# A change to a kernel

A Trainium2 kernel in raw Bass. Each change is traced through the code before it is run; then its result is given, and at the end why.

## The inputs

From the reference program:

~~~python
kernel_name = 'mk_adaln_attn_ffn_d1_seqx_r8_0cfcb1'
~~~

The reference program's inputs, by name, type and shape:

~~~text
x: float32 [8, 128, 128]
cond_1024: float32 [8, 128]
L0_cond_Wx: float32 [128, 128]
L0_cond_Wh: float32 [128, 128]
L0_cond_b: float32 [128]
L0_attn_latent_w: float32 [128, 36]
L0_attn_latent_b: float32 [36]
L0_attn_Wd_w: float32 [16, 128, 36]
L0_attn_Wd_b: float32 [16, 36]
L0_attn_out_w: float32 [576, 128]
L0_attn_out_b: float32 [128]
L0_cond2_conv_b: float32 [128]
L0_cond2_Wp: float32 [128, 128]
L0_cond2_bp: float32 [128]
L0_cond2_Ws: float32 [128, 64]
L0_cond2_bs: float32 [64]
L0_cond2_A_log: float32 [64]
L0_cond2_dt_log: float32 [64]
L0_cond2_Wo: float32 [64, 128]
L0_cond2_bo: float32 [128]
L0_ffn_Wqkv: float32 [6, 128, 3072]
L0_ffn_q_scale: float32 [6, 64]
L0_ffn_k_scale: float32 [6, 64]
L0_ffn_Wo: float32 [6, 1024, 128]
L0_ffn_ln_g: float32 [6, 128]
L0_ffn_ln_b: float32 [6, 128]
L0_ffn_W1: float32 [6, 128, 682]
L0_ffn_b1: float32 [6, 682]
L0_ffn_W2: float32 [6, 341, 128]
L0_ffn_b2: float32 [6, 128]
~~~

## The kernel

This version passes the check below. Parts that the changes do not touch are left out, as marked.

~~~python
from contextlib import ExitStack
import concourse.bass as bass
import numpy as np
from concourse import mybir
ALU = mybir.AluOpType
ACT = mybir.ActivationFunctionType
AX_X = mybir.AxisListType.X
F32 = mybir.dt.float32
BF16 = mybir.dt.bfloat16
F32R = mybir.dt.float32r
I32 = mybir.dt.int32
P = 128
NB = 8
T = 128
D = 128
MASKED = -1e30
AH, AL = 16, 36
ODD = 64
SN = 64
DEPTH, FH, FD, WIN = 6, 16, 64, 32
INNER = FH * FD
FI = 341
FI_CUTS = [(0, 128), (128, 256), (256, FI)]
HALF = FD // 2
UNITS = DEPTH * NB
PV_CUTS = [(0, 6), (6, 11), (11, 16)]
BANK = 512
TANH_CLAMP = 7.99881172180175781
SMALL_SQ = float(np.float32(0.0004) * np.float32(0.0004))
TANH_N = (-2.76076847742355e-16, 2.00018790482477e-13, -8.60467152213735e-11, 5.12229709037114e-08,
          1.48572235717979e-05, 6.37261928875436e-04, 4.89352455891786e-03)
TANH_Q = (1.19825839466702e-06, 1.18534705686654e-04, 2.26843463243900e-03, 4.89352518554385e-03)
BLOCKS = (TANH_N[0:4], TANH_N[3:7], TANH_Q)
CLEAR = ((0, 0, 0), (0, 2, 5), (0, 3, 8))
UPPER = -4096
REST_BANKS_H, REST_BANKS_X = (2, 3), (4, 6)
SUM_BANKS_X = REST_BANKS_H
OWN_BANKS = (5, 7)
Q_TERMS = 7
OFFSET = 12.0
UNROLL = 4
RING = 4
def constants():
    half = np.arange(0, FD, 2, dtype=np.float32)
# ... lines 45 to 49 left out
    scale = (base[None, :] ** power[:, None]).astype(np.float32)
# ... lines 51 to 58 left out
    return {
# ... lines 60 to 63 left out
        "masks": np.stack([np.tile(causal, (1, 4)), np.tile(window, (1, 4))], 1).astype(np.float32),
    }
def parts_of(c, mask):
    c = np.float32(c)
    upper = (c.view(np.int32) & np.int32(mask)).view(np.float32)
    return float(upper), float(c - upper)
def heads_of(tile, n, d=FD):
    return tile.rearrange("p (h d) -> p h d", d=d)
def program(nc, A, out):
    ctx = ExitStack()
    with ctx:
        def sb(name, shape, dt=F32):
            return ctx.enter_context(nc.sbuf_tensor(name, shape, dt))
        def sem(name):
            return ctx.enter_context(nc.semaphore(name))
        bank = ctx.enter_context(nc.psum_tensor("bank", [P, 8, BANK], F32))
        eye = sb("eye", [P, P])
# ... lines 81 to 88 left out
        wh = sb("wh", [D, D])
# ... lines 90 to 120 left out
        X = sb("X", [P, NB, D])
        with nc.sbuf_tensor("diag_h", [P, 2, NB, D], F32R) as diag_h, nc.sbuf_tensor(
# ... lines 123 to 169 left out
        part = sb("part", [P, 2, NB])
        own_at = [0, 0]
        def own(which, *shape):
            size, at = int(np.prod(shape)), own_at[which]
            own_at[which] = at + size
            flat = bank[:, OWN_BANKS[which], at:at + size]
            if len(shape) == 1:
                return flat
            names = "abc"[:len(shape)]
            return flat.rearrange("p (%s) -> p %s" % (" ".join(names), " ".join(names)),
                                  **dict(zip(names[1:], shape[1:])))
        pre = own(0, NB)
        offset = sb("offset", [P, 2])
        offset16 = sb("offset16", [1, D + BANK], BF16)
        signs = sb("signs", [P, 2])
# ... lines 185 to 206 left out
        diag = [tile[:] for tile in diag_tiles]
        tri = [tile[:] for tile in (qT, kT)]
# ... lines 209 to 212 left out
        adds = [qkv_w[:, n, :].rearrange("p (n i c) -> p n i c", n=NB, c=3) for n in range(2)]
        bias_at = [tile[:, :, D - 1, 2] for tile in adds]
        chain = [qkv_w[:, n, :].rearrange("p (n i) -> p n i", n=NB) for n in range(2)]
        ring = nc.dram_tensor('diag_ring', (RING, P, 2, NB, D), F32, kind='Internal').ap()
# ... lines 217 to 235 left out
        split_h = sem("split_h")
        x_split = sem("x_split")
        guess_placed = sem("guess_placed_h")
        minus_placed = [sem("minus_placed_h%d" % half) for half in range(2)]
        diag_upper_h = sem("diag_upper_h")
        diag_lower_h = [sem("diag_lower_h%d" % half) for half in range(2)]
# ... lines 242 to 248 left out
        x_scanned = sem("x_scanned")
# ... lines 250 to 253 left out
        sum_ready = [sem("sum_h"), sem("sum_x")]
# ... lines 255 to 258 left out
        diff_ready = sem("diff_h")
        rest_ready = [sem("rest_h"), sem("rest_x")]
        rest_placed = [sem("rest_placed_h"), sem("rest_placed_x")]
# ... lines 262 to 335 left out
        LAYER_LOADS = 7 * 16
        IN_CONST, IN_ATT, IN_GATE = 8 * 16, 11 * 16, 8 * 16
        block = ctx.enter_context(nc.Block())
        def slots(eng, units, stages, slot):
            def run(i):
                slot(i, i % 2, *(0 <= i - n < units for n in range(stages)), i < units - 1)
            for i in range(4):
                run(i)
            with eng.Fori(2, units // 2 - 1) as pair:
                slot(2 * pair, 0, *[True] * stages, True)
                slot(2 * pair + 1, 1, *[True] * stages, True)
            for i in range(units - 2, units + stages - 1):
                run(i)
        def value(eng, x):
            return x if isinstance(x, int) else eng.snap(x)
        def place(eng, unit):
            return value(eng, unit % NB), value(eng, unit // NB), value(eng, (unit // NB) % 2)
        def one(tile, n):
            return tile[:, n] if isinstance(n, int) else tile[:, bass.ds(n, 1)].rearrange(
                "p a n -> p (a n)")
        def column(name):
            return A[name].rearrange("(p a) -> p a", a=1)
        def over_rows(ap, n):
            return ap.rearrange("(a n) -> a n", a=1).to_broadcast([P, n])
# ... lines 360 to 398 left out
                def row(name):
                    return A[name][bass.ds(layer, 1)]
# ... lines 401 to 410 left out
            def send_diagonals_x(step, slot):
                for d in range(2):
                    src = x_part[d][:, step, :] if isinstance(step, int) else x_part[d][:, bass.ds(step, 1), :].rearrange(
                        "p a n -> p (a n)")
                    dst = bass.AP(ring.tensor, (slot * P * 2 + d) * NB * D, [[2 * NB * D + 1, P], [D, NB], [1, 1]])
                    sp.dma_start(dst, src.unsqueeze(2), allow_slow_non_contiguous=True).then_inc(diag_x_sent, 16)
            def bring_diagonals_x(slot, half):
                rows = slice(4 * half, 4 * half + 4)
                sp.dma_start(diag[1][:, :, rows, :].bitcast(F32), ring[slot][:, :, rows, :]).then_inc(diag_x_ready[half], 16)
            def clear_ring(slot):
                for d in range(2):
                    sp.dma_start(ring[slot][:, d], o_fin[:]).then_inc(ring_clear, 16)
# ... lines 423 to 462 left out
        def _(pool):
# ... lines 464 to 470 left out
            pool.memset(signs[:, 0:1], 1.0)
            pool.memset(signs[:, 1:2], -1.0).then_inc(rnn_const, 1)
            pool.wait_ge(rnn_const, 1)
            for block_, series in enumerate(BLOCKS):
                if block_ != 1:
                    pool.memset(f_add[:, :, block_, 0:1], series[0])
                for r in range(3):
# ... lines 478 to 481 left out
                    pool.memset(rest_seq[:, 3 * block_ + r::9, 3:4], c_low)
            pool.memset(guess_x[:, :, 0:1], OFFSET).then_inc(rnn_const, 1)
            pool.memset(wd[:], 0.0)
            pool.memset(latw[:], 0.0)
# ... lines 486 to 507 left out
            def triangle(n, src, half, done):
                rows = slice(4 * half, 4 * half + 4)
                pool.tensor_tensor(tri[n][:, rows, :], upto[:].unsqueeze(1).to_broadcast([P, 4, D]),
                                   src[:, rows].unsqueeze(2).to_broadcast([P, 4, D]), ALU.mult).then_inc(done, 1)
            def place_sums_x(half, count):
                rows = slice(4 * half, 4 * half + 4)
                src = guess_x[:, rows, 1:]
                pool.wait_ge(guessed, count)
                pool.tensor_tensor(adds[1][:, rows, :, 1], src,
                                   offset[:, 0:1].unsqueeze(2).to_broadcast([P, 4, D]), ALU.add)
                pool.tensor_scalar(adds[1][:, rows, 0:D - 1, 2], src[:, :, 0:D - 1], -1.0, OFFSET, ALU.mult, ALU.add).then_inc(
                    sum_placed[1], 1)
            def diagonal(n, d, half, values, done):
                rows = slice(4 * half, 4 * half + 4)
                pool.tensor_tensor(diag[n][:, d, rows, :], eye[:].unsqueeze(1).to_broadcast([P, 4, D]),
                                   values.unsqueeze(2).to_broadcast([P, 4, D]), ALU.mult).then_inc(done, 1)
            def minus_h(count):
                pool.wait_ge(guess_placed, count)
                pool.tensor_tensor(adds[0][:, 0:4, 0:D - 1, 2], adds[0][:, 0:4, 0:D - 1, 1],
                                   signs[:, 1:2].unsqueeze(2).to_broadcast([P, 4, D - 1]), ALU.mult).then_inc(minus_placed[0], 1)
            def at_step(m):
                return xT[:, bass.ds(m, 1), :].rearrange("p a n -> p (a n)")
            pool.wait_ge(in_x, 64)
            pool.tensor_scalar(minus_eye, eye[:], -1.0, None, ALU.mult).then_inc(rnn_const, 1)
            pool.wait_ge(xT_sb, 2)
            for half in range(2):
# ... lines 534 to 538 left out
            with pool.Fori(0, T) as t:
                this, two = value(pool, t + 1), value(pool, 2 * t)
                counts = [value(pool, two + n) for n in (1, 2, 3, 4)]
                pool.wait_ge(h_static, this)
                triangle(0, h_now[:], 1, tri_h_second)
                pool.wait_ge(split_h, this)
                diagonal(0, 0, 0, part[:, 0, 0:4], diag_upper_h)
                diagonal(0, 1, 0, part[:, 1, 0:4], diag_lower_h[0])
                diagonal(0, 0, 1, part[:, 0, 4:8], diag_upper_h)
                pool.tensor_copy(hT[:, bass.ds(t, 1), :].rearrange("p a n -> p (a n)"), h_now[:]).then_inc(h_ready, 1)
                minus_h(counts[0])
                later = at_step(value(pool, t + 2))
                for half in range(2):
                    pool.wait_ge(sum_ready[1], counts[2 + half])
                    triangle(1, later, half, tri_x)
                pool.wait_ge(x_scanned, this)
                place_sums_x(0, counts[2])
                place_sums_x(1, counts[3])
# ... lines 557 to 560 left out
            pool.tensor_tensor(x_tok[:], x_tok[:], outb[:].unsqueeze(1).to_broadcast([P, NB, D]),
                               ALU.add).then_inc(pool_up, 1)
            def keep(i, par, new, mid, old, ahead):
                if mid:
                    pool.wait_ge(a_x1, value(pool, i))
                    pool.tensor_copy(one(X1, value(pool, i - 1)), x1s[:, 1 - par, :]).then_inc(a_kept, 1)
            slots(pool, NB, 3, keep)
            def slot(i, par, new, score, mid, old, ahead):
                def link(ins, semaphore, count):
                    ins.then_inc(semaphore, 1)
                    pool.wait_ge(semaphore, count)
                i = value(pool, i)
                def chunk(c):
# ... lines 574 to 576 left out
                    o, c_, s_ = (r.rearrange("p (h s d) -> p h s d", s=2, d=HALF)
                                 for r in (qk[:, c, :], rot_c[:, c % 2, :], rot_s[:, c % 2, :]))
                    pool.tensor_tensor(o, c_, s_[:, :, ::-1, :], ALU.add).then_inc(rot_sum, 1)
                    heads_summed = value(pool, four + (c + 1))
                    pool.wait_ge(pool_up, 1)
# ... lines 582 to 589 left out
                def norm():
                    half = place(pool, i - 2)[2]
                    pool.wait_ge(var_ready, i - 1)
                    link(pool.tensor_tensor(rstd[:, 0:1], mv[:, 1:2], eps[:], ALU.add), ln_link, i - 1)
                    pool.tensor_tensor(rstd[:, 1:2], rstd[:, 0:1], halfs[:, 0:1], ALU.pow).then_inc(rstd_ready, 1)
                    pool.tensor_tensor(xmb[:, par, :], xm[:, par, :], one(b2, half), ALU.add).then_inc(xmb_ready, 1)
                if new:
                    twelve = value(pool, 12 * i)
# ... lines 598 to 603 left out
        @block.scalar
        def _(act):
            act.wait_ge(xT_pe, 2)
            act.copy(xT[:, 0:T, 4:8].rearrange("c t b -> c b t"), heads_of(bank[:, 1, :], 4, T)).then_inc(xT_sb, 1)
            act.wait_ge(bp_pe, 1)
            act.activation(bpc[:], bank[:, 3, 0:1], ACT.Identity, bias=bp[:], scale=1.0).then_inc(bpc_ready, 1)
            def lower_h():
                for n in range(4, 8):
                    ins = act.activation(diag[0][:, 1, n, :], eye[:], ACT.Copy, scale=part[:, 1, n:n + 1])
                ins.then_inc(diag_lower_h[1], 1)
            def triangle_mid():
                for n in (2, 3):
                    ins = act.activation(tri[0][:, n, :], upto[:], ACT.Copy, scale=h_now[:, n:n + 1])
                ins.then_inc(tri_h_mid, 1)
            def take_sums_x(half, count):
                sums_ = bank[:, SUM_BANKS_X[half], :]
                act.wait_ge(sum_ready[1], count)
                act.activation(guess_x[:, 4 * half:4 * half + 4, 1:], sums_.rearrange("p (n k) -> p n k", k=D),
                               ACT.Identity, bias=offset[:, 1:2], scale=1.0).then_inc(guessed, 1)
                act.activation(bank[:, REST_BANKS_X[half], :], sums_, ACT.Identity, bias=offset[:, 0:1],
                               scale=-1.0).then_inc(less_guess, 1)
            def place_guess_h(half, count):
                act.wait_ge(sum_ready[0], count)
                act.activation(adds[0][:, 4 * half:4 * half + 4, :, 1], bank[:, half, :].rearrange("p (n k) -> p n k", k=D),
                               ACT.Identity, bias=offset[:, 0:1], scale=1.0).then_inc(guess_placed, 1)
            def less_guess_of_h():
                act.activation(bank[:, REST_BANKS_H[1], :], bank[:, 1, :], ACT.Identity, bias=offset[:, 1:2],
                               scale=-1.0).then_inc(less_guess_h, 1)
            def place_minus_h():
                act.activation(adds[0][:, 4:8, 0:D - 1, 2],
                               bank[:, 1, :].rearrange("p (n k) -> p n k", k=D)[:, :, 0:D - 1], ACT.Identity,
                               bias=offset[:, 1:2], scale=-1.0).then_inc(minus_placed[1], 1)
            def place_rests_x(half, count):
                act.wait_ge(rest_ready[1], count)
                act.copy(adds[1][:, 4 * half:4 * half + 4, :, 0],
                         bank[:, REST_BANKS_X[half], :].rearrange("p (n i) -> p n i", i=D)).then_inc(rest_placed[1], 1)
            def place_rests_h(half, count):
                act.wait_ge(rest_ready[0], count)
                for m in range(2):
                    rows = slice(4 * half + 2 * m, 4 * half + 2 * m + 2)
                    act.copy(adds[0][:, rows, :, 0],
                             bank[:, REST_BANKS_H[half], 2 * m * D:2 * m * D + 2 * D].rearrange(
                                 "p (n i) -> p n i", i=D)).then_inc(rest_placed[0], 1)
            act.wait_ge(in_x, 64)
            act.wait_ge(rnn_const, 2)
# ... lines 649 to 654 left out
            with act.Fori(0, T) as t:
                this, two = value(act, t + 1), value(act, 2 * t)
                counts = [value(act, two + n) for n in (1, 2, 3, 4)]
                act.wait_ge(h_static, this)
                triangle_mid()
                act.wait_ge(less_guess, counts[1])
                place_guess_h(0, counts[0])
                place_guess_h(1, counts[1])
                less_guess_of_h()
                act.wait_ge(split_h, this)
                lower_h()
                place_rests_h(0, counts[0])
                place_minus_h()
                place_rests_h(1, counts[1])
                act.wait_ge(sum_placed[1], counts[1])
                act.wait_ge(rest_placed[1], counts[1])
                take_sums_x(0, counts[2])
                take_sums_x(1, counts[3])
                act.wait_ge(x_scanned, this)
                place_rests_x(0, counts[2])
                place_rests_x(1, counts[3])
            def latent(i, par, new, mid, old, ahead):
# ... lines 677 to 679 left out
                def exp(n, sub):
                    act.wait_ge(a_sub, sub)
                    act.activation(prob[:, 1024 * n:1024 * n + 1024], prob[:, 1024 * n:1024 * n + 1024], ACT.Exp,
                                   scale=float(D // AH) ** -0.5).then_inc(a_exp, 1)
                def probs(c):
                    act.wait_ge(a_pT, four + (c - 3))
                    act.copy(probT[:, 4 * c:4 * c + 4, :], heads_of(bank[:, 4 + c % 2, :], 4, T)).then_inc(a_pTe, 1)
                if new:
                    act.wait_ge(a_kv, i + 1)
                    act.activation(kvT[:, par, :], bank[0:ODD + AL, 7, 0:T], ACT.Identity, bias=latb[:],
                                   scale=1.0).then_inc(a_kvT, 1)
                if mid:
                    exp(1, two)
# ... lines 693 to 706 left out
                if old:
# ... lines 708 to 711 left out
                    act.activation(one(gate_c, b), bank[SN:2 * SN, 0, 0:T], ACT.Tanh, bias=bpc[SN:2 * SN, :],
                                   scale=1.0).then_inc(g_pre, 1)
                if mid:
                    act.wait_ge(a_zT, two - 1)
# ... lines 716 to 724 left out
            act.wait_ge(g_a, 1)
            act.activation(gate_e[:], gate_e[:], ACT.Exp, scale=-1.0).then_inc(g_a, 1)
            act.wait_ge(g_a, 2)
            act.activation(gate_e[:], gate_e[:], ACT.Ln, bias=1.0).then_inc(g_a, 1)
            def bring(unit, par):
                act.wait_ge(x_ready, unit + 1)
                act.copy(xs[:, par, :], one(X, place(act, unit)[0])).then_inc(xs_ready, 1)
            def shifted(unit, par):
                act.wait_ge(xT_ready, unit + 1)
                act.copy(xsT[0:64, par, :], bank[0:64, 4, 0:T])
                act.copy(xsT[64:128, par, 1:T], bank[64:128, 4, 0:T - 1]).then_inc(xsT_ready, 1)
# ... lines 736 to 739 left out
                def square(c):
                    act.wait_ge(qkv_ready, value(act, 6 * i) + (c + 1))
                    if c >= 2 or score:
                        act.wait_ge(ss_ready, four + (c - 1))
                    act.activation(sq[:, c % 2, :], bank[:, c % 2, :], ACT.Square).then_inc(sq_ready, 1)
                def values(c):
                    act.wait_ge(qkv_ready, value(act, 6 * i) + (c + 5))
                    if mid:
                        act.wait_ge(pv_ready, 3 * i - 3)
                    act.copy(v_aug[:, par, 8 * c:8 * c + 8, 0:FD], heads_of(bank[:, c, :], 8)).then_inc(v_ready, 1)
                def exp(n, sub):
                    act.wait_ge(s_sub, sub)
                    act.activation(prob[:, 1024 * n:1024 * n + 1024], prob[:, 1024 * n:1024 * n + 1024], ACT.Exp,
                                   scale=8.0).then_inc(s_exp, 1)
                def probs(c):
                    act.wait_ge(pT_ready, four + (c - 7))
                    act.copy(probT[:, 4 * c:4 * c + 4, :], heads_of(bank[:, 4 + c % 2, :], 4, T)).then_inc(pT_copied, 1)
                def turned(c):
                    act.wait_ge(qkT_ready, four + (c - 3))
                    dst = (qT, kT)[c % 2]
                    h = 4 * (c // 2)
                    act.copy(dst[:, h:h + 4, :], heads_of(bank[:, 4 + c % 2, :], 4, T)).then_inc(qkT_copied, 1)
# ... lines 762 to 813 left out
            shifted(0, 0)
            act.copy(warm[:], eye[:, 0:2]).then_inc(warm_ready, 1)
            act.wait_ge(warm_ready, 1)
            slots(act, UNITS, 4, slot)
        @block.vector
        def _(dve):
# ... lines 820 to 837 left out
            count = [0]
            def step(ins):
                count[0] += 1
                ins.then_inc(rnn_op, 1)
                return count[0]
            def after(n):
                dve.wait_ge(rnn_op, n)
            def upper(dst, src):
                return step(dve.tensor_scalar(dst.bitcast(I32), src.bitcast(I32), UPPER, None, ALU.bitwise_and))
            def tt(dst, a, b, op):
                return step(dve.tensor_tensor(dst, a, b, op))
            def open_step(this):
                dve.wait_ge(h_made, this)
                dve.tensor_copy(h_now[:], h_own).then_inc(h_static, 1)
                dve.tensor_tensor(tri[0][:, 0:2, :], upto[:].unsqueeze(1).to_broadcast([P, 2, D]),
                                  h_own[:, 0:2].unsqueeze(2).to_broadcast([P, 2, D]), ALU.mult).then_inc(tri_h_first, 1)
                n_u = upper(part[:, 0, :], h_own)
                after(n_u)
                dve.tensor_tensor(part[:, 1, :], h_own, part[:, 0, :], ALU.subtract).then_inc(split_h, 1)
            def difference_h(half, count):
                sums_ = bank[:, half, :].rearrange("p (n k) -> p n k", k=D)
                dst = bank[:, REST_BANKS_H[half], :].rearrange("p (n k) -> p n k", k=D)
                placed = adds[0][:, 4 * half:4 * half + 4, :, 1]
                dve.wait_ge(guess_placed, count)
                dve.tensor_scalar(dst[:, :, 0:1], sums_[:, :, 0:1], -1.0, OFFSET, ALU.mult, ALU.add)
                dve.scalar_tensor_tensor(out=dst[:, :, 1:], in0=sums_[:, :, 0:D - 1], scalar=-OFFSET, in1=placed[:, :, 1:],
                                         op0=ALU.add, op1=ALU.subtract).then_inc(diff_ready, 1)
            def fold(n, a, b):
                return dve.tensor_reduce((pre, bias_at[0])[n][:, a:b], chain[n][:, a:b, :], AX_X, ALU.add)
            def placed_x(halves):
                dve.wait_ge(rest_placed[1], halves)
                dve.wait_ge(sum_placed[1], halves)
            def products(dst, a, b):
                return tt(dst, a.unsqueeze(3).to_broadcast([P, a.shape[1], 2, 2]),
                          b.unsqueeze(2).to_broadcast([P, a.shape[1], 2, 2]), ALU.mult)
            def tanh():
# ... lines 874 to 936 left out
                dve.tensor_tensor_scan(
                    q_trace.rearrange("p n k -> p (n k)"), q_keep.rearrange("p n k -> p (n k)"),
                    q_seq[:].rearrange("p n k -> p (n k)"), 0.0, ALU.mult, ALU.add).then_inc(h_made, 1)
            dve.wait_ge(rnn_const, 2)
            dve.wait_ge(in_x, 64)
            dve.wait_ge(in_rnn, 48)
            for n, w in enumerate((wh, wx)):
                w_upper = w_tmp[:, n, :]
                after(upper(w_upper, w[:]))
                dve.tensor_copy(w_part[:, n, 0], w_upper)
                dve.tensor_tensor(w_part[:, n, 1], w[:], w_upper, ALU.subtract).then_inc(w_split, 1)
            dve.wait_ge(xT_sb, 2)
            after(upper(x_part[0], xT[:, 0:T, :]))
            dve.tensor_tensor(x_part[1], xT[:, 0:T, :], x_part[0], ALU.subtract).then_inc(x_split, 1)
            dve.tensor_copy(bias_at[1], rnn_b[:].to_broadcast([P, NB])).then_inc(x_split, 1)
            open_step(1)
            with dve.Fori(0, T // UNROLL) as turn:
                count[0] = 0
                dve.sem_clear(rnn_op)
                for u in range(UNROLL):
                    t = UNROLL * turn + u
                    this, two = value(dve, t + 1), value(dve, 2 * t)
                    counts = [value(dve, two + n) for n in (1, 2, 3, 4)]
                    quarters = [value(dve, 4 * t + n) for n in (1, 2, 3, 4)]
                    def placed_h(m):
                        dve.wait_ge(rest_placed[0], quarters[m])
                        if m % 2 == 0:
                            dve.wait_ge(minus_placed[m // 2], this)
                    placed_x(counts[0])
                    n_x = step(fold(1, 0, 4))
                    difference_h(0, counts[0])
                    placed_x(counts[1])
                    fold(1, 4, 8).then_inc(x_scanned, 1)
                    after(n_x)
                    for m in range(4):
                        placed_h(m)
                        if m == 2:
                            dve.wait_ge(x_scanned, this)
                        n_h = step(fold(0, 2 * m, 2 * m + 2))
                    after(n_h)
                    tanh()
                    open_step(value(dve, t + 2))
            def maxima(n, ready, done_max, done_sub, count):
                scores = bank[:, 2:4, :].rearrange("p a (h t) -> p (a h) t", t=T)
                dve.wait_ge(ready, count + 1)
                dve.tensor_reduce(mx[:, n, :], scores, AX_X, ALU.max).then_inc(done_max, 1)
                dve.wait_ge(done_max, count + 1)
                dve.tensor_tensor(prob[:, 1024 * n:1024 * n + 1024].rearrange("p (h t) -> p h t", t=T), scores,
                                  mx[:, n, :].unsqueeze(2).to_broadcast([P, 8, T]), ALU.subtract).then_inc(done_sub, 1)
            def latent(i, par, new, mid, old, ahead):
                i = value(dve, i)
                if new:
                    for c in (0, 1):
                        dve.wait_ge(a_q, 2 * i + (c + 1))
                        dve.tensor_tensor(qT[0:ODD + AL, 4 * c:4 * c + 4, :], heads_of(bank[0:ODD + AL, c, :], 4, T),
                                          wdb[:, 4 * c:4 * c + 4].unsqueeze(2).to_broadcast([ODD + AL, 4, T]),
                                          ALU.add).then_inc(a_qT, 1)
                    maxima(0, a_s, a_mx, a_sub, 2 * i)
                if mid:
# ... lines 996 to 1006 left out
                if mid:
                    j = value(dve, i - 1)
                    dve.wait_ge(a_o, i)
                    if not (isinstance(i, int) and i < 3):
                        dve.wait_ge(a_kept, i - 2)
                    dve.tensor_tensor(x1s[:, 1 - par, :], bank[:, 6, 0:D], one(x_tok, j), ALU.add).then_inc(a_x1, 1)
            dve.wait_ge(in_att, IN_ATT)
            dve.wait_ge(pool_up, 3)
            slots(dve, NB, 3, latent)
            last = [0]
            def link(ins):
                last[0] += 1
                ins.then_inc(g_v, 1)
                dve.wait_ge(g_v, last[0])
# ... lines 1021 to 1039 left out
            def slot(i, par, new, score, mid, old, ahead):
# ... lines 1041 to 1045 left out
                def rotate(c):
                    head = heads_of(bank[:, c % 2, :], 8)
                    dve.wait_ge(sq_ready, four + (c + 1))
                    if c >= 2 or score:
                        dve.wait_ge(rot_sum, twelve + (3 * c - 5))
                    for n, dst in ((0, rot_c), (1, rot_s)):
                        table = rope_l[:, bass.ds(layer, 1), 2 * (c % 2) + n, :]
                        ins = dve.tensor_tensor(heads_of(dst[:, c % 2, :], 8), head, table.to_broadcast([P, 8, FD]),
                                                ALU.mult)
                    ins.then_inc(rot_ready, 1)
                    dve.tensor_reduce(ss[:, c, :], heads_of(sq[:, c % 2, :], 8), AX_X, ALU.add).then_inc(ss_ready, 1)
                def normalise(c):
                    a, b = PV_CUTS[c]
                    o = bank[:, 6 + c % 2, 0:(b - a) * (FD + 1)].rearrange("p (h d) -> p h d", d=FD + 1)
                    rd = rden[:, a:b]
                    three = 3 * i + (c - 5)
                    dve.wait_ge(pv_ready, three)
                    dve.reciprocal(rd, o[:, :, FD]).then_inc(pv_den, 1)
                    dve.wait_ge(pv_den, three)
                    dve.tensor_tensor(heads_of(att[:, a * FD:b * FD], b - a), o[:, :, 0:FD],
                                      rd.unsqueeze(2).to_broadcast([P, b - a, FD]), ALU.mult).then_inc(att_ready, 1)
# ... lines 1067 to 1081 left out
                if old:
# ... lines 1083 to 1085 left out
                    dve.wait_ge(hg_ready, count)
                    dve.tensor_tensor(gate_in[:], bank[:, 7, 0:FI], bias[:, FI:2 * FI], ALU.add).then_inc(gate_ready, 1)
                    dve.wait_ge(hg_ready, count + 1)
                    dve.tensor_tensor(bank[:, 6, 0:FI], bank[:, 6, 0:FI], bias[:, 0:FI], ALU.add).then_inc(val_ready, 1)
                if old:
                    dve.wait_ge(val_ready, i - 2)
                    dve.wait_ge(gelu_ready, i - 2)
                    dve.tensor_tensor(hg[:], bank[:, 6, 0:FI], gate_g[:], ALU.mult).then_inc(mul_ready, 1)
                if mid:
                    mine = xm[:, par, :]
                    dve.wait_ge(o_ready, i - 1)
                    dve.tensor_tensor(mine, bank[:, 6, 0:D], one(X, place(dve, i - 2)[0]), ALU.add).then_inc(xm_ready, 1)
                    dve.wait_ge(sh_ready, i - 1)
                    dve.bn_stats(stats[:, 0, :], mine[:, 0:64])
# ... lines 1100 to 1104 left out
                if old:
                    dve.wait_ge(y_ready, i - 2)
                    dve.wait_ge(xmb_ready, i - 2)
                    dve.tensor_tensor(one(X, batch_k), bank[:, 7, 0:D], xmb[:, 1 - par, :], ALU.add).then_inc(x_ready, 1)
                if mid:
                    dve.wait_ge(rstd_ready, i - 1)
# ... lines 1111 to 1115 left out
            dve.wait_ge(x_ready, NB + UNITS)
            dve.tensor_tensor(o_fin[:], X[:], X1[:], ALU.add).then_inc(fin_ready, 1)
        @block.tensor
        def _(pe):
            pe.wait_ge(in_x, 64)
            for half in range(2):
                for b in range(4):
                    ins = pe.transpose(bank[:, half, b * T:(b + 1) * T], x_tok[:, 4 * half + b, :], eye[:])
                ins.then_inc(xT_pe, 1)
            pe.transpose(bank[:, 2, 0:NB], cond[:], eye[0:NB, 0:NB]).then_inc(cond_pe, 1)
            pe.wait_ge(in_const, IN_CONST)
            pe.matmul(bank[:, 3, 0:1], wp[:], conv_b[:], start=True, stop=True).then_inc(bp_pe, 1)
            def times(dst, n, w, d, a, b):
                return pe.matmul(dst, w_part[:, n, w], diag[n][:, d, a:b, :].rearrange("p n k -> p (n k)"),
                                 start=False, stop=True, skip_group_check=True)
            def sums_x(half, count):
                pe.wait_ge(tri_x, count)
                pe.matmul(bank[:, SUM_BANKS_X[half], :], wx[:], tri[1][:, 4 * half:4 * half + 4, :].rearrange("p n k -> p (n k)"),
                          start=True, stop=True).then_inc(sum_ready[1], 1)
            def offset_h():
                for half in range(2):
                    pe.matmul(bank[:, half, :], offset16[:, 0:D], offset16[:, D:], start=True, stop=True,
                              skip_group_check=True)
            def sums_h(half, a, b):
                return pe.matmul(bank[:, half, (a - 4 * half) * D:(b - 4 * half) * D], wh[:],
                                 tri[0][:, a:b, :].rearrange("p n k -> p (n k)"), start=False, stop=True,
                                 skip_group_check=True)
            def rests_x(half, count, landed):
                a, b = 4 * half, 4 * half + 4
                at = bank[:, REST_BANKS_X[half], :]
                rows = at.rearrange("p (n k) -> p n k", k=D)
                pe.wait_ge(guessed, count)
                pe.wait_ge(less_guess, count)
                pe.matmul(rows, eye[:], guess_x[:, a:b, 0:D], start=False, stop=True, skip_group_check=True)
                pe.wait_ge(diag_x_ready[half], landed)
                for d in range(2):
                    for w in range(2):
                        ins = times(at, 1, w, d, a, b)
                ins.then_inc(rest_ready[1], 1)
# ... lines 1155 to 1160 left out
                ins = pe.matmul(bank[:, bnk, :], eye[:], x_tok[:, 0:4, :].rearrange("p n k -> p (n k)"), start=True, stop=True)
            ins.then_inc(banks_begun, 1)
            sums_x(0, 1)
            sums_x(1, 2)
            rests_x(0, 1, 16)
            rests_x(1, 2, 16)
            offset_h()
            with pe.Fori(0, T) as t:
                this, two = value(pe, t + 1), value(pe, 2 * t)
                counts = [value(pe, two + n) for n in (1, 2, 3, 4)]
                landed = value(pe, 16 * t + 32)
                quarters = [value(pe, 4 * t + n) for n in (2, 4)]
                pe.wait_ge(tri_h_first, this)
                sums_h(0, 0, 2)
                pe.wait_ge(tri_h_mid, this)
                sums_h(0, 2, 4).then_inc(sum_ready[0], 1)
                pe.wait_ge(tri_h_second, this)
                sums_h(1, 4, 8).then_inc(sum_ready[0], 1)
                for half in range(2):
                    if half == 0:
                        pe.wait_ge(diff_ready, this)
                    else:
                        pe.wait_ge(guess_placed, counts[1])
                        pe.wait_ge(less_guess_h, this)
                        pe.matmul(bank[:, REST_BANKS_H[1], :].rearrange("p (n k) -> p n k", k=D)[:, :, 1:], eye[:],
                                  adds[0][:, 4:8, 0:D - 1, 1], start=False, stop=True, skip_group_check=True)
                    for d, made, count in ((0, diag_upper_h, counts[half]), (1, diag_lower_h[half], this)):
                        pe.wait_ge(made, count)
                        for w in range(2):
                            ins = times(bank[:, REST_BANKS_H[half], :], 0, w, d, 4 * half, 4 * half + 4)
                    ins.then_inc(rest_ready[0], 1)
                for half in range(2):
                    pe.wait_ge(rest_placed[0], quarters[half])
                    sums_x(half, counts[2 + half])
                for half in range(2):
                    rests_x(half, counts[2 + half], landed)
                pe.wait_ge(minus_placed[1], this)
                offset_h()
            def transposed(dst, src, cols, n, done):
                for m in range(n):
                    ins = pe.transpose(dst[:, m * T:(m + 1) * T], src[:, cols + m * P:cols + (m + 1) * P], eye[:])
                ins.then_inc(done, 1)
            def prob_block(h):
                return 1024 * (h // 8) + 512 * (h % 2) + P * (h % 8 // 2)
            def probs_transposed(c, done):
                for m in range(4):
                    at = prob_block(4 * c + m)
                    ins = pe.transpose(bank[:, 4 + c % 2, m * T:(m + 1) * T], prob[:, at:at + P], eye[:])
                ins.then_inc(done, 1)
            def mask(which):
                for bnk in (2, 3):
                    pe.matmul(bank[:, bnk, :], eye16[:], masks[:, which, :], start=True, stop=True)
            def scores(n, q, k, width, done):
                for m in range(4):
                    for odd in (0, 1):
                        rows = slice(64 * odd, 64 * odd + width)
                        ins = pe.matmul(bank[:, 2 + odd, m * T:(m + 1) * T], q[rows, 4 * n + m, :], k(rows, 4 * n + m),
                                        start=False, stop=True, skip_group_check=True)
                ins.then_inc(done, 1)
            def latent(i, par, new, mid, old, ahead):
# ... lines 1221 to 1224 left out
                def probs(c):
                    pe.wait_ge(a_exp, two + (c // 2 - 1))
                    if c >= 2:
                        pe.wait_ge(a_pTe, four + (c - 5))
                    elif old:
                        pe.wait_ge(a_zTe, two + (c - 3))
                    probs_transposed(c, a_pT)
                def all_scores(n):
                    if n == 1 or mid:
                        pe.wait_ge(a_sub, two + n)
                    mask(0)
                    pe.wait_ge(a_qT, two + (n + 1))
                    scores(n, qT, lambda rows, m: kvT[rows, par, :], AL, a_s)
                if new:
                    hb = hT[:, 1:, bass.ds(i, 1)].rearrange("c t a -> c (t a)")
                    if mid and not old:
                        pe.wait_ge(a_kna, i)
                    pe.matmul(bank[0:ODD + AL, 7, 0:T], latw[:], hb, start=True, stop=True).then_inc(a_kv, 1)
                    for c in (0, 1):
                        if mid:
# ... lines 1245 to 1251 left out
                    pe.wait_ge(a_kvT, i + 1)
                    pe.transpose(bank[:, 7, T:T + ODD + AL], kvT[:, par, :], eye[0:ODD + AL, 0:ODD + AL]).then_inc(
                        a_kn, 1)
                if mid:
# ... lines 1256 to 1315 left out
            def turn(unit, par):
                pe.wait_ge(xs_ready, unit + 1)
                pe.transpose(bank[:, 4, 0:T], xs[:, par, :], eye[:]).then_inc(xT_ready, 1)
# ... lines 1319 to 1328 left out
                def project(c):
                    at = (0, INNER, BANK, INNER + BANK, 2 * INNER, 2 * INNER + BANK)[c]
                    if c >= 2:
                        pe.wait_ge(rot_ready, four + (c - 1))
                    elif score:
                        pe.wait_ge(v_ready, two + (c - 1))
                    pe.matmul(bank[:, c % 2, :], xsT[:, par, :], w[:, at:at + BANK], start=True,
                              stop=True).then_inc(qkv_ready, 1)
                def probs(c):
                    if c % 2 == 0:
                        pe.wait_ge(s_exp, two + (c // 2 - 3))
                    if score:
                        pe.wait_ge(qkT_copied, four + (c - 3))
                    elif c < 2:
                        pe.wait_ge(attT_copied, two + (c - 5))
                    else:
                        pe.wait_ge(pT_copied, four + (c - 9))
                    probs_transposed(c, pT_ready)
                def turn_qk(c):
                    pe.wait_ge(qk_ready, four + (c - 3))
                    if c < 2 and old:
                        pe.wait_ge(attT_copied, two + (c - 5))
                    elif c >= 2 and mid:
                        pe.wait_ge(pT_copied, four + (c - 9))
                    elif c >= 2 or mid:
                        pe.wait_ge(qkT_copied, four + (c - 5))
                    transposed(bank[:, 4 + c % 2, :], qk[:, c, :], 0, 4, qkT_ready)
                def masked(n):
                    if n == 1 or mid:
                        pe.wait_ge(s_sub, two + (n - 2))
                    mask(1)
                def all_scores(n):
                    pe.wait_ge(qkT_copied, four + (2 * n - 2))
                    scores(n, qT, lambda rows, m: kT[rows, m, :], FD, s_ready)
# ... lines 1363 to 1377 left out
                def widen():
                    pe.wait_ge(xnT_copied, i - 2)
                    for c in (0, 1):
                        if mid:
                            pe.wait_ge(att_ready, 3 * i + (c - 4))
                        elif c == 0:
                            pe.wait_ge(x_ready, i + 5)
                        pe.matmul(bank[:, 7 - c, 0:FI], xnT[:], w1_k[:, (1 - c) * FI:(2 - c) * FI],
                                  start=True, stop=True).then_inc(hg_ready, 1)
                def turn_att(c):
                    pe.wait_ge(att_ready, 3 * i - 3)
                    pe.wait_ge(pT_copied, four + (c - 5))
                    transposed(bank[:, 4 + c, :], att, 512 * c, 4, attT_ready)
                def attention_out():
                    wo_j = o_w[:, bass.ds(place(pe, i - 2)[2], 1)]
                    pe.wait_ge(attT_copied, two - 2)
                    if old:
                        pe.wait_ge(mul_ready, i - 2)
                    for m in range(8):
                        ins = pe.matmul(bank[:, 6, 0:D], attT[:, m, :], wo_j[:, :, m, :].rearrange("p a n -> p (a n)"),
                                        start=(m == 0), stop=(m == 7))
                    ins.then_inc(o_ready, 1)
                def turn_hidden():
                    pe.wait_ge(mul_ready, i - 2)
                    for m, (a, b) in enumerate(FI_CUTS):
                        ins = pe.transpose(bank[0:b - a, 7, m * T:(m + 1) * T], hg[:, a:b], eye[:])
                    ins.then_inc(hgT_ready, 1)
                def narrow():
                    pe.wait_ge(hgT_copied, i - 2)
                    for m, (a, b) in enumerate(FI_CUTS):
                        ins = pe.matmul(bank[:, 7, 0:D], hgT[0:b - a, m, :],
                                        w2_k[0:b - a, :, m, :].rearrange("p a n -> p (a n)"),
                                        start=(m == 0), stop=(m == 2))
                    ins.then_inc(y_ready, 1)
# ... lines 1412 to 1473 left out
_INS = ["x", "cond_1024", "L0_cond_Wx", "L0_cond_Wh", "L0_cond_b", "L0_attn_latent_w", "L0_attn_latent_b",
# ... lines 1475 to 1478 left out
_OUT = ((NB, T, D), "float32")
def kernel(**inputs):
# ... lines 1481 to 1486 left out
    for name, a in given.items():
        arrays[f"in_{name}"] = a
        aps[name] = nc.dram_tensor(f"in_{name}", a.shape, mybir.dt.from_np(a.dtype), kind="ExternalInput").ap()
    out = nc.dram_tensor("out_0", _OUT[0], F32, kind="ExternalOutput").ap()
# ... lines 1491 to 1493 left out
~~~

## The check

Each version is built for the chip and then run in the instruction-level simulator with its race detector on. The run must end, and the outputs must be finite and agree with the reference within bounds. A version can fail by a data race, a semaphore race, a deadlock, NaN or inf, wrong values, a read of memory that it has not written, or a refusal by the build. The simulator fills memory that was never written with NaN and refuses most reads of bytes that still belong to an earlier tile.

## Change 1, to the kernel above

~~~diff
--- before.py
+++ after.py
@@ -35,6 +35,7 @@
 UPPER = -4096
 REST_BANKS_H, REST_BANKS_X = (2, 3), (4, 6)
 SUM_BANKS_X = REST_BANKS_H
+SUMS_H = ((0, 2, 4), (2, 4, 0), (4, 8, 1))
 OWN_BANKS = (5, 7)
 Q_TERMS = 7
 OFFSET = 12.0
@@ -521,10 +522,6 @@
                 rows = slice(4 * half, 4 * half + 4)
                 pool.tensor_tensor(diag[n][:, d, rows, :], eye[:].unsqueeze(1).to_broadcast([P, 4, D]),
                                    values.unsqueeze(2).to_broadcast([P, 4, D]), ALU.mult).then_inc(done, 1)
-            def minus_h(count):
-                pool.wait_ge(guess_placed, count)
-                pool.tensor_tensor(adds[0][:, 0:4, 0:D - 1, 2], adds[0][:, 0:4, 0:D - 1, 1],
-                                   signs[:, 1:2].unsqueeze(2).to_broadcast([P, 4, D - 1]), ALU.mult).then_inc(minus_placed[0], 1)
             def at_step(m):
                 return xT[:, bass.ds(m, 1), :].rearrange("p a n -> p (a n)")
             pool.wait_ge(in_x, 64)
@@ -546,7 +543,7 @@
                 diagonal(0, 1, 0, part[:, 1, 0:4], diag_lower_h[0])
                 diagonal(0, 0, 1, part[:, 0, 4:8], diag_upper_h)
                 pool.tensor_copy(hT[:, bass.ds(t, 1), :].rearrange("p a n -> p (a n)"), h_now[:]).then_inc(h_ready, 1)
-                minus_h(counts[0])
+                diagonal(0, 1, 1, part[:, 1, 4:8], diag_lower_h[1])
                 later = at_step(value(pool, t + 2))
                 for half in range(2):
                     pool.wait_ge(sum_ready[1], counts[2 + half])
@@ -607,10 +604,6 @@
             act.copy(xT[:, 0:T, 4:8].rearrange("c t b -> c b t"), heads_of(bank[:, 1, :], 4, T)).then_inc(xT_sb, 1)
             act.wait_ge(bp_pe, 1)
             act.activation(bpc[:], bank[:, 3, 0:1], ACT.Identity, bias=bp[:], scale=1.0).then_inc(bpc_ready, 1)
-            def lower_h():
-                for n in range(4, 8):
-                    ins = act.activation(diag[0][:, 1, n, :], eye[:], ACT.Copy, scale=part[:, 1, n:n + 1])
-                ins.then_inc(diag_lower_h[1], 1)
             def triangle_mid():
                 for n in (2, 3):
                     ins = act.activation(tri[0][:, n, :], upto[:], ACT.Copy, scale=h_now[:, n:n + 1])
@@ -622,17 +615,19 @@
                                ACT.Identity, bias=offset[:, 1:2], scale=1.0).then_inc(guessed, 1)
                 act.activation(bank[:, REST_BANKS_X[half], :], sums_, ACT.Identity, bias=offset[:, 0:1],
                                scale=-1.0).then_inc(less_guess, 1)
-            def place_guess_h(half, count):
+            def place_guess_h(third, count):
+                a, b, at = SUMS_H[third]
                 act.wait_ge(sum_ready[0], count)
-                act.activation(adds[0][:, 4 * half:4 * half + 4, :, 1], bank[:, half, :].rearrange("p (n k) -> p n k", k=D),
+                act.activation(adds[0][:, a:b, :, 1], bank[:, at, 0:(b - a) * D].rearrange("p (n k) -> p n k", k=D),
                                ACT.Identity, bias=offset[:, 0:1], scale=1.0).then_inc(guess_placed, 1)
             def less_guess_of_h():
                 act.activation(bank[:, REST_BANKS_H[1], :], bank[:, 1, :], ACT.Identity, bias=offset[:, 1:2],
                                scale=-1.0).then_inc(less_guess_h, 1)
-            def place_minus_h():
-                act.activation(adds[0][:, 4:8, 0:D - 1, 2],
-                               bank[:, 1, :].rearrange("p (n k) -> p n k", k=D)[:, :, 0:D - 1], ACT.Identity,
-                               bias=offset[:, 1:2], scale=-1.0).then_inc(minus_placed[1], 1)
+            def place_minus_h(half, count):
+                rows = slice(4 * half, 4 * half + 4)
+                act.wait_ge(guess_placed, count)
+                act.activation(adds[0][:, rows, 0:D - 1, 2], adds[0][:, rows, 0:D - 1, 1], ACT.Copy,
+                               scale=-1.0).then_inc(minus_placed[half], 1)
             def place_rests_x(half, count):
                 act.wait_ge(rest_ready[1], count)
                 act.copy(adds[1][:, 4 * half:4 * half + 4, :, 0],
@@ -658,13 +653,13 @@
                 act.wait_ge(h_static, this)
                 triangle_mid()
                 act.wait_ge(less_guess, counts[1])
-                place_guess_h(0, counts[0])
-                place_guess_h(1, counts[1])
+                thirds = [value(act, 3 * t + n) for n in (1, 2, 3)]
+                for third in range(3):
+                    place_guess_h(third, thirds[third])
                 less_guess_of_h()
-                act.wait_ge(split_h, this)
-                lower_h()
+                place_minus_h(0, thirds[1])
                 place_rests_h(0, counts[0])
-                place_minus_h()
+                place_minus_h(1, thirds[2])
                 place_rests_h(1, counts[1])
                 act.wait_ge(sum_placed[1], counts[1])
                 act.wait_ge(rest_placed[1], counts[1])
@@ -854,14 +849,14 @@
                 n_u = upper(part[:, 0, :], h_own)
                 after(n_u)
                 dve.tensor_tensor(part[:, 1, :], h_own, part[:, 0, :], ALU.subtract).then_inc(split_h, 1)
-            def difference_h(half, count):
-                sums_ = bank[:, half, :].rearrange("p (n k) -> p n k", k=D)
-                dst = bank[:, REST_BANKS_H[half], :].rearrange("p (n k) -> p n k", k=D)
-                placed = adds[0][:, 4 * half:4 * half + 4, :, 1]
-                dve.wait_ge(guess_placed, count)
+            def difference_h(third, placed, count):
+                a, b, at = SUMS_H[third]
+                sums_ = bank[:, at, 0:(b - a) * D].rearrange("p (n k) -> p n k", k=D)
+                dst = bank[:, REST_BANKS_H[0], a * D:b * D].rearrange("p (n k) -> p n k", k=D)
+                dve.wait_ge(guess_placed, placed)
                 dve.tensor_scalar(dst[:, :, 0:1], sums_[:, :, 0:1], -1.0, OFFSET, ALU.mult, ALU.add)
-                dve.scalar_tensor_tensor(out=dst[:, :, 1:], in0=sums_[:, :, 0:D - 1], scalar=-OFFSET, in1=placed[:, :, 1:],
-                                         op0=ALU.add, op1=ALU.subtract).then_inc(diff_ready, 1)
+                dve.scalar_tensor_tensor(out=dst[:, :, 1:], in0=sums_[:, :, 0:D - 1], scalar=-OFFSET,
+                                         in1=adds[0][:, a:b, 1:, 1], op0=ALU.add, op1=ALU.subtract).then_inc(diff_ready, 1)
             def fold(n, a, b):
                 return dve.tensor_reduce((pre, bias_at[0])[n][:, a:b], chain[n][:, a:b, :], AX_X, ALU.add)
             def placed_x(halves):
@@ -957,20 +952,22 @@
                     t = UNROLL * turn + u
                     this, two = value(dve, t + 1), value(dve, 2 * t)
                     counts = [value(dve, two + n) for n in (1, 2, 3, 4)]
+                    thirds = [value(dve, 3 * t + n) for n in (1, 2)]
                     quarters = [value(dve, 4 * t + n) for n in (1, 2, 3, 4)]
                     def placed_h(m):
                         dve.wait_ge(rest_placed[0], quarters[m])
                         if m % 2 == 0:
                             dve.wait_ge(minus_placed[m // 2], this)
                     placed_x(counts[0])
-                    n_x = step(fold(1, 0, 4))
-                    difference_h(0, counts[0])
+                    n_x = step(fold(1, 0, 2))
+                    for third in range(2):
+                        difference_h(third, thirds[third], counts[third])
                     placed_x(counts[1])
-                    fold(1, 4, 8).then_inc(x_scanned, 1)
+                    fold(1, 2, 8).then_inc(x_scanned, 1)
                     after(n_x)
                     for m in range(4):
                         placed_h(m)
-                        if m == 2:
+                        if m == 1:
                             dve.wait_ge(x_scanned, this)
                         n_h = step(fold(0, 2 * m, 2 * m + 2))
                     after(n_h)
@@ -1133,13 +1130,13 @@
                 pe.matmul(bank[:, SUM_BANKS_X[half], :], wx[:], tri[1][:, 4 * half:4 * half + 4, :].rearrange("p n k -> p (n k)"),
                           start=True, stop=True).then_inc(sum_ready[1], 1)
             def offset_h():
-                for half in range(2):
-                    pe.matmul(bank[:, half, :], offset16[:, 0:D], offset16[:, D:], start=True, stop=True,
+                for at in (4, 0, 1):
+                    pe.matmul(bank[:, at, :], offset16[:, 0:D], offset16[:, D:], start=True, stop=True,
                               skip_group_check=True)
-            def sums_h(half, a, b):
-                return pe.matmul(bank[:, half, (a - 4 * half) * D:(b - 4 * half) * D], wh[:],
-                                 tri[0][:, a:b, :].rearrange("p n k -> p (n k)"), start=False, stop=True,
-                                 skip_group_check=True)
+            def sums_h(third):
+                a, b, at = SUMS_H[third]
+                pe.matmul(bank[:, at, 0:(b - a) * D], wh[:], tri[0][:, a:b, :].rearrange("p n k -> p (n k)"), start=False,
+                          stop=True, skip_group_check=True).then_inc(sum_ready[0], 1)
             def rests_x(half, count, landed):
                 a, b = 4 * half, 4 * half + 4
                 at = bank[:, REST_BANKS_X[half], :]
@@ -1164,6 +1161,7 @@
             sums_x(1, 2)
             rests_x(0, 1, 16)
             rests_x(1, 2, 16)
+            pe.wait_ge(rest_placed[1], 1)
             offset_h()
             with pe.Fori(0, T) as t:
                 this, two = value(pe, t + 1), value(pe, 2 * t)
@@ -1171,16 +1169,16 @@
                 landed = value(pe, 16 * t + 32)
                 quarters = [value(pe, 4 * t + n) for n in (2, 4)]
                 pe.wait_ge(tri_h_first, this)
-                sums_h(0, 0, 2)
+                sums_h(0)
                 pe.wait_ge(tri_h_mid, this)
-                sums_h(0, 2, 4).then_inc(sum_ready[0], 1)
+                sums_h(1)
                 pe.wait_ge(tri_h_second, this)
-                sums_h(1, 4, 8).then_inc(sum_ready[0], 1)
+                sums_h(2)
                 for half in range(2):
                     if half == 0:
-                        pe.wait_ge(diff_ready, this)
+                        pe.wait_ge(diff_ready, counts[1])
                     else:
-                        pe.wait_ge(guess_placed, counts[1])
+                        pe.wait_ge(guess_placed, value(pe, 3 * t + 3))
                         pe.wait_ge(less_guess_h, this)
                         pe.matmul(bank[:, REST_BANKS_H[1], :].rearrange("p (n k) -> p n k", k=D)[:, :, 1:], eye[:],
                                   adds[0][:, 4:8, 0:D - 1, 1], start=False, stop=True, skip_group_check=True)
~~~

### Trace

1. The diff in order.
 - `SUMS_H = ((0, 2, 4), (2, 4, 0), (4, 8, 1))`: new table of first row, end row and bank.
 - Pool: `minus_h` removed; `diagonal(0, 1, 1, part[:, 1, 4:8], diag_lower_h[1])` added.
 - ACT: `lower_h` removed with its `split_h` wait; `place_guess_h` by thirds (banks 4, 0, 1); `place_minus_h(half, count)` now SBUF to SBUF, incrementing `minus_placed[half]`.
 - ACT loop: `thirds` = 3t+1, 3t+2, 3t+3, and reordered calls.
 - DVE: `difference_h` by thirds, reading banks 4 and 0, writing bank 2; two `diff_ready` per step.
 - DVE loop: x folds cut 0:2 and 2:8; `x_scanned` wait moved to m == 1.
 - PE: `offset_h` over banks 4, 0, 1; `sums_h(third)`, each incrementing `sum_ready[0]`.
 - PE preamble: `pe.wait_ge(rest_placed[1], 1)` before the first `offset_h()`.
 - PE loop: `diff_ready` to `counts[1]`, `guess_placed` to 3t+3.

2. Counts. Does any semaphore disagree with its new rate? `sum_ready[0]` rises by 3 per step; ACT waits 1, 2, 3 at t=0, 193, 194, 195 at t=64, and 382, 383, 384 at t=127. `guess_placed` rises by 3, with DVE waiting 3t+1 and 3t+2, PE 3t+3, and ACT 3t+2 and 3t+3. `diff_ready` rises by 2, and `counts[1]` is 2t+2. `minus_placed[0]` and `[1]` each rise once per step, matching DVE's `this`. `diag_lower_h[1]` rises once per step. All printed counts agree.

3. Pool diagonal. Does it read `part[:, 1, 4:8]` too early? Pool already passed `pool.wait_ge(split_h, this)`, and DVE increments `split_h` on the instruction that writes `part[:, 1, :]`. The operands `eye`, `part` and `diag` are SBUF, so the GpSimd ban on PSUM is respected. For reuse of `diag[0][:, 1, 4:8]`, the next `split_h` comes from `open_step(t + 2)`, after DVE has waited for `rest_placed[0]`, which follows the PE reads through `rest_ready[0]`. This closes.

4. The minus columns. Is `adds[0][..., 1]` complete when ACT reads it? `place_minus_h(0, thirds[1])` waits for `guess_placed` 3t+2, covering rows 0 to 3; the call for half 1 waits for 3t+3. The waits matter because same-engine completion is not taken for granted. Writes stop at `0:D - 1`, so they miss `bias_at[0]` at column D-1. DVE's waits before m = 0 and m = 2 still cover each half.

5. DVE folds. Does `fold(0, 2, 4)` get its bias? It reads `chain[0]`, including the bias column that `bias_at[0]` aliases. `tanh` and its left-out lines are not needed to see the call `fold(1, 2, 8)`: that writes `pre` (index n selects `(pre, bias_at[0])[1]`), namely `bias_at[0][:, 2:8]`, and increments `x_scanned`. The m == 1 wait precedes the read of rows 2 to 3. Rows 0 to 1 are covered by `after(n_x)`. The second fold reads rows 2 to 7 only after `placed_x(counts[1])`, so this closes.

6. `difference_h` operands. Third 0 reads bank 4 columns 0:256 and writes bank 2 columns 0:256; third 1 reads bank 0 columns 0:256 and writes bank 2 columns 256:512. The `scalar_tensor_tensor` has one PSUM tensor input and one SBUF input, within VectorE's limit of one from PSUM. PE reaches bank 2 only after `diff_ready` 2t+2.

7. Bank 4, first half of a step. It is also `REST_BANKS_X[0]`. Can `take_sums_x(0, counts[2])` overwrite it under DVE's read? ACT needs `sum_ready[1]` 2t+3. PE increments that after `rest_placed[0]` 4t+2, which follows `rest_ready[0]`, whose matmuls followed `diff_ready`. So DVE is finished by then.

8. Bank 4, preamble. PE runs `rests_x(0, 1, 16)` into bank 4, and the added `rest_placed[1] >= 1` orders ACT's copy before `offset_h()`. The ACT preamble copy is left out, but DVE's `placed_x(counts[0])` needs the same first increment.

9. Bank 4, end of a step. Does the loop order the same copy before the same overwrite? PE at t=0: `rests_x(0, 3, 32)` accumulates into bank 4 and sets `rest_ready[1]` to 3; `rests_x(1, 4, 32)` uses bank 6; then
`pe.wait_ge(minus_placed[1], this)` and `offset_h()`,
whose first matmul is `bank[:, 4, :]` with `start=True`. ACT at t=0 runs `take_sums_x(0, 3)`, `take_sums_x(1, 4)`, `act.wait_ge(x_scanned, this)`, then `place_rests_x(0, 3)`, which reads bank 4 and raises `rest_placed[1]` to 3.
 The wait on `minus_placed[1]` is met by `place_minus_h(1, ...)`, issued before `take_sums_x`, so it says nothing about the later copy.

10. Can another wait order them? PE's `rests_x(1)` waits for `guessed` and `less_guess` 2t+4, both raised by `take_sums_x(1)`, before the copy in ACT's queue. It also waits for `diag_x_ready[1]` from the sync queue, whose loop is left out; the printed helper only loads `diag[1]`, and no printed line ties it to `rest_placed[1]`. After `offset_h` comes `tri_h_first`, then `sums_h(0)` into bank 4; `tri_h_first` is raised by DVE's `open_step`, which has not waited for the new `rest_placed[1]`. The first wait that stands behind it is `tri_h_mid`, an ACT increment issued after the copy, and it gates `sums_h(1)`, too late for bank 4. Nothing orders ACT's read with PE's two writes.

11. The same pair at t=64: the copy needs `rest_ready[1]` 131, while `offset_h` needs `minus_placed[1]` 65, already met. At t=127 it repeats. Before the change `offset_h` touched only banks 0 and 1, so this wait was enough. The Trainium skill's PSUM page says TensorE writing and ScalarE reading one bank and quadrant together is a collision and is not arbitrated. When PE wins, the x rests of rows 0 to 3 become the offset product, so values would suffer too.

12. Weighing. Counts, operands, folds and the Pool move hold. The fault is the unordered pair on bank 4 between `offset_h()` and `place_rests_x(0, ...)`, met on the first loop trip; the preamble received a guard, the loop did not. The wrong values are a consequence of the same race, and the race detector should report it first. The forecast is a data race.

Verdict before the run: it fails with a data race (chance of passing: 4 in 100).

### Result

The version failed with a data race.

~~~text
PsumBankConflict: PSUM bank conflict (core 0): PE WRITE(bank) and the earlier Activation READ(bank) both use PSUM bank 4, partitions 0-31, and nothing orders them: the earlier instruction is Activation instruction #25 and engine PE is only synchronized with Activation instructions through #24.
Prior Instruction I-1015 : ACT TensorCopy wait:S[rest_x]>=R[Activation_tmp_1003] out=[dt.float32@qkv_w_set+3072:[[6144, 128], [3, 512]]] in=[dt.float32@bank_set+2048:[[4096, 128], [1, 512]]]  update:S[rest_placed_x]++1
Current Instruction I-3370 :  PE Matmult wait:S[minus_placed_h1]>=R[PE_tmp_3299] out=[dt.float32@bank_set+2048:[[4096, 128], [1, 512]]] in=[dt.bfloat16@offset16_set+128:[[640, 1], [1, 512]], dt.bfloat16@offset16_set:[[640, 1], [1, 128]]] start_tensor_calc=True stop_tensor_calc=True tile_size=(32, 128) tile_position=(0, 0) 
~~~

## Trying a fix

Steps 9 to 11 found this fault: the PE write to bank 4 is `offset_h()` behind `minus_placed_h1`, and the Activation read #25 is `place_rests_x(0, counts[2])`, updating `rest_placed_x`. The loop needs `rest_placed[1]` at 2t+3 before `offset_h()`; that also covers `sums_h(0)`.

~~~diff
--- before.py
+++ after.py
@@ -1194,4 +1194,5 @@
                     rests_x(half, counts[2 + half], landed)
                 pe.wait_ge(minus_placed[1], this)
+                pe.wait_ge(rest_placed[1], counts[2])
                 offset_h()
             def transposed(dst, src, cols, n, done):
~~~

The copy of bank 4 raises `rest_placed[1]` to 2t+3, so PE now starts `offset_h()` behind it on every trip. No cycle arises: the copy needs `rest_ready[1]` 2t+3, issued earlier by PE, and `x_scanned`, which DVE raises without anything PE issues after this wait. The later increment to 2t+4 comes from the same ACT queue. The left-out preamble and a second race hidden behind the first remain the risk, but the printed orderings of banks 0, 1 and 2 hold. Chance of passing: 88 in 100.

The patched version passed the check.

The pass confirms that the added wait on `rest_placed[1]` cures the race; the patched version was not run on a chip. It keeps the whole change. It orders a little more than the fault asks: the writes of `offset_h()` to banks 0 and 1 also come behind ACT's copy, which only bank 4 needs. The `minus_placed[1]` wait stays although `place_minus_h` no longer reads PSUM. No other printed place needs the same mend.

## Why change 1 failed

The deciding rule is that a wait on one ACT instruction does not cover a read that ACT issues later. It comes from the message, which says how far PE is synchronized with ACT. Before the change `offset_h()` wrote only banks 0 and 1, and `place_minus_h` was ACT's last read of bank 1, so the old wait sufficed. The Trainium skill's PSUM page adds that engines sharing a bank and quadrant are not arbitrated: a chip could be harmed, by `PSUM_COLLISION` and wrong data, if the two accesses overlap in time (not run).

The trace in hindsight. The forecast was right. Steps 9 and 10 decided it. One slip: step 5 says that `fold(1, 2, 8)` "writes `pre`"; index 1 selects `bias_at[0]`, as the same sentence goes on to say. The recounted values hold: `sum_ready[0]` waits of 193 to 195 at t=64, and 131 against 65 in step 11. The result settles the doubt over `diag_x_ready[1]`, whose sync loop is left out: nothing there ordered the pair. Step 8 leaned on a left-out ACT preamble; the patched version keeps that guard and passes. The wrong values in step 11 were not observed, since the race stopped the run.

To carry over. When a change gives a PSUM bank a second use, recheck every existing wait before the new write against the last access to that bank by each other engine, in the loop as well as the preamble. A wait on an earlier instruction of such an engine does not cover its later access.
